# A change to a kernel

A Trainium2 kernel in raw Bass. Each change is traced through the code before it is run; then its result is given, and at the end why.

## The kernel

This version passes the check below. Parts that the changes do not touch are left out, as marked.

~~~python
from contextlib import ExitStack
import concourse.bass as bass
from concourse import mybir
F32 = mybir.dt.float32
F16 = mybir.dt.float16
I32 = mybir.dt.int32
ALU = mybir.AluOpType
ACT = mybir.ActivationFunctionType
AX_X = mybir.AxisListType.X
ds = bass.ds
def build(nc, x, W_q, W_k, W_v, qkv_w, qkv_b, out_w, out_b, gate_w, gate_b, sh_w1, sh_b1, sh_w2,
          sh_b2, ew1, eb1, ew2, eb2, out):
    NBATCH, SEQ, D = x.shape
    P = 128
    T = NBATCH * SEQ // P
    CB = SEQ // P
    E, _, I = ew1.shape
    NE = E + 1
    CH = I // P
    TOPK = 2
    BT = 2
    BR = BT * P
    NBLK = (TOPK * T * P + E * (BR - 1)) // BR
    LOOPED = (NBLK - 3) // 4
    REST = NBLK - 4 * LOOPED
# ... lines 26 to 28 left out
    RW = 2 * D + 2 * E
    ER = T * P + BR
# ... lines 31 to 34 left out
    NG = 4
    GT, GB = T // NG, NBATCH // NG
# ... lines 37 to 42 left out
    XS = 8.0
# ... lines 44 to 58 left out
    with ctx:
        def sb(name, shape, dt):
            return ctx.enter_context(nc.sbuf_tensor(name, shape, dt))
        def sem(name):
            return ctx.enter_context(nc.semaphore(name))
        xres = sb("xres", [P, T, D], F32)
        xn = sb("xn", [P, T, D], F32)
        hl = sb("hl", [P, T, RW], F16)
        xT = sb("xT", [P, T, 2 * P], F16)
# ... lines 68 to 79 left out
        ident16 = sb("ident16", [P, P], F16)
# ... lines 81 to 121 left out
        xg = sb("xg", [P, 4, 2 * BR], F16)
# ... lines 123 to 132 left out
        brow_i = sb("brow_i", [P, NBLK], I32)
# ... lines 134 to 147 left out
        bexp = sb("bexp", [P, NBLK, E], F32)
        bexpf = sb("bexpf", [P, NBLK], F32)
        bexp_i = sb("bexp_i", [P, NBLK], I32)
# ... lines 151 to 153 left out
        ps = ctx.enter_context(nc.psum_tensor("ps", [P, 8, 512], F32))
        rows_dram = nc.dram_tensor("rows0", [T * P, 2 * D], F16, kind="Internal").ap()
        y_dram = nc.dram_tensor("ysorted0", [NT * P, D], F32, kind="Internal").ap()
        region_dram = nc.dram_tensor("rows1", [E * ER + BR, RW], F16, kind="Internal").ap()
        ytok_dram = nc.dram_tensor("ytok1", [TOPK * T * P, D], F32, kind="Internal").ap()
        qk_dram = nc.dram_tensor("qk1", [2, HG, P, 2 * SEQ], F16, kind="Internal")
        erow = gy[:, :, :, :].rearrange("p v u d -> p (v u d)").bitcast(F16)[:, 0:4 * BT * RW].rearrange(
            "p (v t n) -> p v t n", v=4, t=BT)
        shifted = onerow[:, :, :, :, :].rearrange("p u c k n -> p (u c k n)").bitcast(F32)[:, 0:T * E].rearrange(
# ... lines 163 to 168 stand in the diff
            "p (v t n) -> p v t n", v=4, t=BT)[:, :, :, D:D + E]
        pad_dest = pad[:, :].bitcast(I32)[:, D:D + E]
        glog = cum[:, :, :].rearrange("p e t -> p (e t)")[:, 0:3 * GT * E].rearrange("p (t e) -> p t e", e=E)
# ... lines 172 to 190 left out
        ahi, alo = xg[:, 0, 0:SEQ], xg[:, 1, 0:SEQ]
        def part(at, n, dt=F32):
            return scratch[:, at:at + n].bitcast(dt) if dt != F32 else scratch[:, at:at + n]
# ... lines 194 to 197 left out
        grow = part(0, 8 * D, F16).rearrange("p (u n) -> p u n", u=8)
# ... lines 199 to 211 left out
        for at, n, b in ((B2, D, sh_b2), (BV, D, qkv_b[2 * D:3 * D]), (BO, D, out_b), (BQK, D, qkv_b[0:D]),
                         (BQK + D, D, qkv_b[D:2 * D]), (BG, E, gate_b)):
            rows = min(P, n)
# ... lines 215 to 217 left out
        x_in = [sem(f"x_in{g}") for g in range(NG)]
# ... lines 219 to 237 left out
        class Ln:
# ... lines 239 to 242 left out
            rstd = sem("ln_rstd")
            norm = sem("ln_norm")
            hi = sem("ln_hi")
# ... lines 246 to 252 stand in the diff
            stats = sem("n_stats")
            merge = sem("n_merge")
            var = sem("n_var")
# ... lines 256 to 259 left out
            lo = sem("n_lo")
            turned = sem("n_turned")
            xT = sem("n_xT")
        class Post:
# ... lines 264 to 269 left out
            lo = sem("p_lo")
            added = sem("p_added")
            turned = sem("p_turned")
            xT = sem("p_xT")
# ... lines 274 to 283 left out
            table = sem("p_table")
            padded = sem("p_padded")
            load = [sem(f"p_load{v}") for v in range(4)]
# ... lines 287 to 300 left out
        class Moe:
            def __init__(self, r):
                self.ahead = AHEAD[r]
                if r == 0:
# ... lines 305 to 307 left out
                    self.step = sem("m0_step")
# ... lines 309 to 313 left out
                    self.index = sem("m0_index")
                    self.tok = sem("m0_tok")
                    self.rows_out = sem("m0_rows_out")
                    self.rows = [sem(f"m0_rows{u}") for u in range(4)]
                    self.ygath = [sem(f"m0_ygath{u}") for u in range(4)]
                self.up = sem(f"m{r}_up")
                self.gelu = sem(f"m{r}_gelu")
                self.hi = sem(f"m{r}_hi")
# ... lines 322 to 338 stand in the diff
            return ps[:, 2 * (b % 2):2 * (b % 2) + 2, :]
        def gate_bank(b):
# ... lines 341 to 344 left out
        ROOTS = ps[:, 7, 0:2 * CB * 2].rearrange("p (t j) -> p t j", j=2)
        WB = ps[:, 0, :]
# ... lines 347 to 352 stand in the diff
            full = sem("t_full")
            hi = sem("t_hi")
# ... lines 355 to 371 left out
        AT = {"maxima1": 1, "back0": 1, "turn": 2, "QK": 4, "values": 5, "back1": 6, "maxima0": 9, "attn": 9, "out": 12}
# ... lines 373 to 408 left out
        LAST = NBATCH - 1
        def attention(start, body, end):
# ... lines 411 to 421 left out
            at, before = len(first) + len(second), second
            for b in range(NBATCH):
                output, ahead, project = b > 0, b < LAST, b < LAST - 1
                kinds = names(b, output, ahead, project, project)
                group = b // GB + 3 if b % GB == 1 and b < LAST - 2 else None
                split = sum(t <= CB * (b + 2) for t, _ in NEXT)
                body(b, b % 2, Body(b, at, kinds, last_fills(b - 1, before), group, split), output, ahead, project)
                at, before = at + len(kinds), kinds
# ... lines 430 to 433 left out
        TB = [ps[:, u, :].bitcast(F16) for u in range(2)]
        LB = [ps[:, 4 + u, :].bitcast(F16) for u in range(4)]
# ... lines 436 to 442 left out
        def group(ap, g):
            return ap[:, ds(GT * g, GT), :]
# ... lines 445 to 448 left out
        def laid_rows(par, r, last, at=0):
# ... lines 450 to 454 left out
        def block_rows(row):
            return region_dram[ds(row, BR), :].rearrange("(j p) n -> p j n", p=P)
# ... lines 457 to 460 left out
        def two(ap, t):
            return ap[:, ds(2 * t, 2), :]
        @block.sync
        def _(sp):
            sp.dma_start(batches(xrows, 0), batches(xd, 0)).then_inc(x_in[0], 16)
            for i, w in enumerate((W_q, W_k, W_v)):
                sp.dma_start(wnat[:, i, :], w).then_inc(wa_in, 16)
            for g in range(1, NG):
                sp.dma_start(batches(xrows, g), batches(xd, g)).then_inc(x_in[g], 16)
# ... lines 470 to 474 left out
            for at, n, rows, c, b in BIASES:
                sp.dma_start(bnat[0:rows, c:c + n // rows], b).then_inc(bias_in, 16)
# ... lines 477 to 480 left out
            def one(w, e):
                return w[ds(e, 1), :, :].rearrange("a p n -> (a p) n")
# ... lines 483 to 490 left out
            for at, n, rows, c, b in BIASES:
                for r, half in ((0, bhi), (1, blo)):
                    sp.dma_start(bt[r:r + 1, at:at + n], half[0:rows, c:c + n // rows]).then_inc(bias_rows, 16)
# ... lines 494 to 497 left out
            sp.dma_start(block_rows(E * ER), pads()).then_inc(Post.padded, 16)
            for par in range(2):
                sp.dma_start(laid_rows(par, 3, [[1, 2 * SEQ]]), fixed[:, :]).then_inc(fixed_in, 16)
            def store_rows():
                m, l = moe[0], Ln
# ... lines 503 to 518 stand in the diff
                    skip_runtime_bounds_check_because="VectorE kept it within 0 and that")[1]
            def load_blocks():
                sp.wait_ge(Post.table, 1)
                ends = registers(pad_i, 0, E, E * ER - BR)
                for x in range(E):
                    sp.dma_start(block_rows(ends[x]), pads()).then_inc(Post.padded, 16)
                sp.wait_ge(Post.padded, 16 * (E + 1))
                for n in range(TOPK * T - 4, TOPK * T):
# ... lines 527 to 535 stand in the diff
                with sp.Fori(1, LOOPED) as i:
                    rows = registers(brow_i, 4 * i, 4, E * ER)
                    for v in range(4):
                        fetch(4 * i + v, v, rows[v])
                rows = registers(brow_i, 4 * LOOPED, REST, E * ER)
                for v in range(REST):
                    fetch(4 * LOOPED + v, v, rows[v])
            def lay_high(b):
                sp.wait_ge(Att.hi, b + 1)
                for r in range(2):
                    sp.dma_start(laid_rows(b % 2, r, [[3 * SEQ, 2], [1, SEQ]]), qkhi[:, b % 2, :]).then_inc(Att.laid, 16)
            def lay_low(b):
                sp.wait_ge(Att.qk, b + 1)
                sp.dma_start(laid_rows(b % 2, 2, [[1, SEQ]]), qklo[:, b % 2, 0:SEQ]).then_inc(Att.laid, 16)
                sp.dma_start(laid_rows(b % 2, 0, [[1, SEQ]], at=SEQ), qklo[:, b % 2, SEQ:2 * SEQ]).then_inc(Att.laid, 16)
# ... lines 551 to 579 left out
            def load_results():
                m = moe[1]
                for u in range(4):
                    sp.wait_ge(m.y_out[u], 16 * BT * len(range(u, NBLK, 4)))
# ... lines 584 to 592 left out
            for first, n in STORES:
                sp.wait_ge(moe[1].last, added(CB * (first + n) // GC))
                sp.dma_start(od[:, ds(first, n), :], xrows[:, ds(first, n), :]).then_inc(stored, 16)
            sp.wait_ge(stored, 16 * len(STORES))
        @block.gpsimd
        def _(pool):
# ... lines 599 to 657 left out
            with pool.Fori(0, E // 2 - 1) as i:
                split_expert(2 * i, 1, 32 * (i + 1))
                split_expert(2 * i + 1, 0, 32 * (i + 2))
            pool.wait_ge(Ln.lo, NG)
            for g in range(NG):
                pool.tensor_tensor(group(xres, g), group(xres, g), group(xn, g), ALU.add).then_inc(Ln.added, 1)
# ... lines 664 to 669 left out
            def moe_rows():
                m = moe[0]
                for u in range(4):
                    pool.sem_inc(m.y_out[u], 16)
# ... lines 674 to 680 stand in the diff
                            pool.wait_ge(m.down, m.ahead + f - 6)
                        pool.indirect_dma_start(grow[:, BT * (f % 4) + t, :], None, rows_dram,
                                                bass.IndirectOffsetOnAxis(ap=tok_i[:, n:n + 1], axis=0))\
                            .then_inc(m.rows[f % 4], 16)
                pool.wait_ge(m.rows_out, 16 * NG)
                for f in range(NBLK):
                    fetch_rows(f)
                for u in range(4):
                    pool.wait_ge(m.y_out[u], 16 * (len(range(u, NBLK, 4)) + 1))
            m0 = moe[0]
            shared = m0.ahead + NBLK
            result = 2 + NBLK + m0.ahead
            RAMP = ((), ((m0.y, result + 1),), ((m0.gelu, shared + 3),), ((m0.y, result + 2),),
                    ((m0.gelu, shared + 4),), ((m0.y, result + 3),), (), ((m0.gelu, shared + 5),),
                    ((Next.lo, 1),), ((Next.turned, 1),), ((Next.xT, 1),), ((Att.full, 1),),
                    ((Att.hi, 1),), ((Att.qk, 1),), ((Next.norm, 2),), ((Next.lo, 2),),
                    ((Next.turned, 2),), ((Next.xT, 2),), ((Att.hi, 2),), ((Att.qk, 2),))
            GATHER_AT = {6: 7, 7: 16, 8: 44, 9: 50, 10: 57, 11: 64, 12: 121, 13: 126, 14: 133, 15: 140}
            BEHIND_ATTENTION = ((Att.prob, 253), (Att.prob, 254), (Att.prob, 255), (Att.prob, 256), (Att.pv, 64), (Att.oT, 32),
                                (Att.attn, 32), (Att.ahi, 16), (Att.alo, 16), (Att.done, 16), (Post.var, NG),
                                (Post.norm, NG), (Post.hi, NG), (Post.lo, NG), (Post.turned, 2), (Post.turned, 4))
# ... lines 702 to 708 left out
            def fetch_y(f):
                for c in range(CB):
                    for k in range(TOPK):
# ... lines 712 to 717 left out
                        pool.indirect_dma_start(gy[:, f % 4, TOPK * c + k, :], None, y_dram,
                                                bass.IndirectOffsetOnAxis(ap=slot_i[:, k, t:t + 1], axis=0))\
                            .then_inc(moe[0].ygath[f % 4], 16)
            def combine(f):
                pool.wait_ge(moe[0].ygath[f % 4], 64 * (f // 4 + 1))
# ... lines 723 to 726 left out
                pool.tensor_tensor(two(xres, f), two(xres, f), y[:, :, 0, :], ALU.add).then_inc(Next.combined, 1)
# ... lines 728 to 734 left out
            def next_rows(g):
                first, n = NEXT[g]
                pool.wait_ge(Next.lo, g)
# ... lines 738 to 746 left out
                pool.tensor_tensor(h[:, :, D:2 * D], xnb, h[:, :, 0:D], ALU.subtract).then_inc(Next.lo, 1)
# ... lines 748 to 754 left out
            def post_lo(g):
                pool.wait_ge(Post.hi, g + 1)
                h = group(hl, g)
                pool.tensor_tensor(h[:, :, D:2 * D], group(xn, g), h[:, :, 0:D], ALU.subtract).then_inc(Post.lo, 1)
# ... lines 759 to 784 left out
            def post_send(first, end):
                g = first // GT
                assert (end - 1) // GT == g
                pool.wait_ge(Post.lo, g + 1)
                pool.wait_ge(Post.slot, max(g, 1))
                for t in range(first, end):
                    for k in range(TOPK):
# ... lines 792 to 795 left out
                        pool.indirect_dma_start(
                            region_dram, bass.IndirectOffsetOnAxis(ap=slot_i[:, k, t:t + 1], axis=0),
                            hl[:, t, :], None).then_inc(moe[0].rows[n % 4], 16)
            def send_results():
                m = moe[1]
                most = pool.to_reg(TOPK * T * P - 1)
                for n in range(NBLK):
                    u = n % 4
                    pool.wait_ge(m.y, 2 + m.ahead + n + 1)
                    for t in range(BT):
                        if t and n + 3 < NBLK:
                            pool.wait_ge(m.up, m.ahead + n + 4)
# ... lines 808 to 815 left out
            pool.wait_ge(moe[0].ygath[1], 64)
# ... lines 817 to 819 left out
            pool.wait_ge(moe[0].last, 2)
            fetch_y(4)
            next_root(2)
            pool.wait_ge(moe[0].y, 2 + NBLK + NS)
            for g in range(3, len(NEXT)):
                first = NEXT[g][0] // CB
                for f in range(first, first + GB):
# ... lines 827 to 829 left out
                    if f + 1 < first + GB:
                        if f < 7:
                            pool.wait_ge(moe[0].last, 2 * (f - 2))
# ... lines 833 to 849 left out
            for g in range(1, NG):
                post_send(GT * g, GT * (g + 1))
            send_results()
        @block.tensor
        def _(pe):
# ... lines 855 to 870 stand in the diff
                        o = GATE[:, E * t:E * (t + 1)]
                        hi, lo = xT[:, t, 0:P], xT[:, t, P:2 * P]
                        mm(o, hi, gws[:, 0, :], True, False)
                        mm(o, hi, gws[:, 1, :], False, False)
# ... lines 875 to 886 stand in the diff
                def turn(b):
                    if b % GB == 0:
                        pe.wait_ge(x_in[b // GB], 16)
                    if b >= 1:
                        pe.wait_ge(Ln.xT, b)
                    for c in range(CB):
                        last = pe.transpose(TURNED_X[:, c * P:(c + 1) * P], xres[:, CB * b + c, :], ident32[:, :])
                    last.then_inc(Ln.turned, 1)
# ... lines 895 to 899 left out
                def other_weights():
                    pe.wait_ge(wnat_in, 5 * 16)
                    pe.wait_ge(Mix.kv, NBATCH - 1)
# ... lines 903 to 905 left out
                def project(b):
                    pe.wait_ge(Ln.xT, b + 1)
# ... lines 908 to 912 left out
                def mean(b):
# ... lines 914 to 917 left out
                    for c in range(CB):
                        at = CB * (b % 2) + c
# ... lines 920 to 943 left out
            def post_turn(o, b):
                pe.wait_ge(Post.lo, b // GB + 1)
                for c in range(CB):
                    for h in range(2):
                        at = c * 2 * P + h * P
                        last = pe.transpose(o[:, at:at + P], hl[:, 2 * b + c, h * D:(h + 1) * D], ident16[:, :])
                return last
            def post_logits(o, b):
                pe.wait_ge(Post.xT, b + 1)
                for c in range(CB):
                    on, t = o[:, E * c:E * (c + 1)], CB * b + c
                    hi, lo = xT[:, t, 0:P], xT[:, t, P:2 * P]
# ... lines 956 to 973 left out
            def moe_blocks(r):
# ... lines 975 to 980 left out
                def up(q, u, e, hi, lo):
# ... lines 982 to 990 left out
                    last.then_inc(m.up, 1)
                def down_routed(n, u, e):
                    pe.wait_ge(m.split, n + 1)
                    pe.wait_ge(m.y, m.ahead + n + 1)
                    for c in range(CH):
                        f = slice(c * D, (c + 1) * D)
                        whi, wlo = w2s[:, ds(e, 1), 0, f], w2s[:, ds(e, 1), 1, f]
                        for k, (h, w) in enumerate(((hhi, whi), (hlo, whi), (hhi, wlo))):
                            for t in range(BT):
                                at = c * BR + t * P
                                last = pe.matmul(YB[u % 2][:, t, :], h[:, u % 2, at:at + P], w,
                                                 start=(c, k, t) == (0, 0, 0), stop=(c, k, t) == (CH - 1, 2, BT - 1),
                                                 skip_group_check=True)
                    last.then_inc(m.down, 1)
                def up_shared(n):
                    up(turn_of(m, n), turn_of(m, n), E, two(xT, n)[:, :, 0:P], two(xT, n)[:, :, P:2 * P])
                def down_shared(n):
# ... lines 1008 to 1010 left out
                    for c in range(CH):
                        for t in range(BT):
                            at = c * BR + t * P
                            pe.matmul(YB[q % 2][:, t, :], h32[:, q % 2, at:at + P], w2f[:, c * D:(c + 1) * D],
                                      start=(c, t) == (0, 0), stop=False, skip_group_check=True)
                    for t in range(BT):
                        last = pe.matmul(YB[q % 2][:, t, :], ones16[:, :], bt[:, B2:B2 + D],
                                         start=False, stop=t == BT - 1, skip_group_check=True)
                    last.then_inc(m.down, 1)
                def number(g, u):
                    pe.wait_ge(m.onehot, g + 1)
                    pe.wait_ge(m.numbered, g + 1)
                    for c in range(4):
                        for k in range(TOPK):
# ... lines 1025 to 1042 stand in the diff
                    down_shared(0)
                    rank()
                    mm(IDX, zero16[:, :], zero16[:, 0:NT], True, False)
                    for n in range(1, m.ahead):
                        if n + 1 < m.ahead:
                            up_shared(n + 1)
                        if 4 <= n < 8:
# ... lines 1050 to 1057 stand in the diff
                def last_group_beside_shared():
                    g = NG - 1
                    pe.wait_ge(Post.xT, GB * g)
                    pe.wait_ge(Att.done, NBATCH)
                    up_shared(0)
                    up_shared(1)
                    for b in range(GB * g, NBATCH):
                        if b >= GB * g + 2:
                            pe.wait_ge(Post.xT, b - 1)
                        post_turn(TB[b % 2], b).then_inc(Post.turned, 1)
                    pe.wait_ge(Post.xT, NBATCH)
                    for b in range(GB * g, NBATCH):
                        last = post_logits(GATE3[:, CB * E * (b - GB * g):], b)
# ... lines 1071 to 1087 left out
                    last_group_beside_shared()
                def experts(n, k):
                    return nc.values_load_multi_w_load_instructions(
# ... lines 1091 to 1114 stand in the diff
                def weigh_loaded(f):
                    pe.wait_ge(*Post.y_landed[f])
                    if f >= NC // 2 + 2:
# ... lines 1118 to 1137 left out
            def next_turn(b):
                pe.wait_ge(Next.lo, b + 1)
# ... lines 1140 to 1144 left out
                last.then_inc(Next.turned, 1)
# ... lines 1146 to 1150 left out
            def turn_ahead(body, b):
                o = attn_fill(body, "turn").bitcast(F16)
                pe.wait_ge(Next.lo, body.split)
                for c in range(CB):
                    for h in range(2):
                        at = c * 2 * P + h * P
# ... lines 1157 to 1162 left out
            def project_on(o, b):
                pe.wait_ge(Next.xT, b + 1)
                hi, lo = two(xT, b)[:, :, 0:P], two(xT, b)[:, :, P:2 * P]
# ... lines 1166 to 1172 left out
            def values(body, b):
                o = attn_fill(body, "values")
                for c in range(CB):
                    t = 2 * b + c
                    hi, lo = xT[:, ds(t, 1), 0:P], xT[:, ds(t, 1), P:2 * P]
# ... lines 1178 to 1308 left out
                turn_back(body, b, 1)
                turn_attn(body, b)
                out_project(body, b)
# ... lines 1312 to 1318 stand in the diff
            attention(attn_start, attn_body, attn_end)
            moe_blocks(1)
        @block.scalar
        def _(act):
            def norm():
                l = Ln
                def scaled_rows(g):
                    act.wait_ge(l.rstd, 3)
                    for t in range(GT * g, GT * (g + 1)):
                        last = act.activation(xn[:, t, :], xres[:, t, :], ACT.Identity, bias=shift[:, t:t + 1],
                                              scale=rstd[:, t:t + 1])
                    last.then_inc(l.by_act, 1)
                def hi(g):
                    if g % 2:
# ... lines 1333 to 1355 stand in the diff
                    act.activation(two(xT32, b), TURNED_X.rearrange("p (c n) -> p c n", c=CB), ACT.Copy)\
                        .then_inc(Ln.xT, 1)
                def deviations():
                    act.wait_ge(Ln.var, 1)
                    act.activation(deviation[:, :], var[:, :], ACT.Sqrt, bias=epsq[:, 0:1], scale=SEQ * SEQ / D)\
                        .then_inc(Ln.by_act, 1)
                def sums(b):
# ... lines 1363 to 1366 left out
                    act.activation(qvs[:, b % 4, :, :, :], bank[:, :, 0:3:2, :], ACT.Copy)
                    for c in range(CB):
                        for j in range(2):
                            at = CB * (b % 2) + c
                            last = act.activation(junk[:, 4 * (b % 2) + 2 * c + j, :], qkv_bank(b, c)[:, j * D:(j + 1) * D],
                                                  ACT.Square, accum_out=ssq[:, b // 2 % 2, at, j:j + 1])
# ... lines 1373 to 1378 left out
                def other_weights():
# ... lines 1380 to 1382 left out
                    act.activation(wbT[:, 0, :], WB, ACT.Copy, scale=WS).then_inc(wT_hi, 1)
# ... lines 1384 to 1386 left out
                act.activation(wa32[:, :], ps[:, 0, 0:3 * D], ACT.Copy).then_inc(wa_made, 1)
                copy_x(2)
                for p in range(NBATCH // 2):
# ... lines 1390 to 1398 left out
                    if p == 1:
                        act.wait_ge(wnat_in, 5 * 16)
                        act.activation(gws[:, 0, :], gstage, ACT.Copy, scale=WS).then_inc(gate_split, 1)
# ... lines 1402 to 1407 left out
            def post_hi(g):
                act.wait_ge(Post.norm, g + 1)
                act.activation(group(hl, g)[:, :, 0:D], group(xn, g), ACT.Copy).then_inc(Post.hi, 1)
            def post_copy(o, b):
                act.activation(two(xT, b), o[:, 0:4 * P].rearrange("p (c f) -> p c f", c=CB), ACT.Copy)\
                    .then_inc(Post.xT, 1)
# ... lines 1414 to 1419 left out
            def post_exp(p):
                act.wait_ge(Post.shifted, p + 1)
                act.activation(part_of(prob, p), part_of(shifted, p), ACT.Exp, scale=1.0 / PS).then_inc(Post.exp, 1)
            def moe_blocks(r):
                m = moe[r]
                if r == 0:
                    act.wait_ge(m.shifted, 1)
                    act.activation(prob[:, :, :], prob[:, :, :], ACT.Exp, scale=1.0 / PS).then_inc(m.exp, 1)
                else:
                    post_std(NG - 1)
                def gelu(q, u, e):
                    act.wait_ge(m.up, q + 1)
                    for c in range(CH):
                        f = slice(c * BR, (c + 1) * BR)
                        last = act.activation(h32[:, u % 2, f], HB[u % 2][:, f], ACT.Gelu_apprx_tanh,
                                              bias=b1T[:, ds(e * CH + c, 1)], scale=1.0 / PS)
                    last.then_inc(m.gelu, 1)
                def gelu_shared(n):
                    q = turn_of(m, n)
                    if m.ahead <= n < m.ahead + 2:
                        act.wait_ge(m.split, NBLK - 1 + n - m.ahead)
# ... lines 1441 to 1443 left out
                def gelu_routed(n, u, e):
                    if isinstance(n, int) and n < 2:
# ... lines 1446 to 1448 left out
                    gelu(m.ahead + n, u, e)
                def experts(n, k):
# ... lines 1451 to 1459 stand in the diff
                    post_hi(NG - 1)
                    gelu_shared(0)
                    for b in range(first, NBATCH):
                        act.wait_ge(Post.turned, b - first + 1)
                        post_copy(TB[b % 2], b)
# ... lines 1465 to 1468 left out
                def number(g):
                    act.wait_ge(m.inblk, g + 1)
                    for c in range(4):
                        last = act.activation(oneblk[:, g % 2, c, :, :], oneblk[:, g % 2, c, :, :], ACT.Copy,
                                              scale=ids_c[:, 4 * g + c:4 * g + c + 1])
# ... lines 1474 to 1479 left out
                        gelu_shared(n)
                if r == 0:
# ... lines 1482 to 1493 stand in the diff
                                   scale=wtop[:, k, ds(T // 2 + t, 1)])
                with act.Fori(1, LOOPED) as i:
# ... lines 1496 to 1510 stand in the diff
            def next_hi(g):
                act.wait_ge(Next.norm, g + 1)
                act.activation(next_group(hl, g)[:, :, 0:D], xnb[:, 0:NEXT[g][1], :], ACT.Copy).then_inc(Next.hi, 1)
            def next_copy(b):
                act.wait_ge(Next.turned, b + 1)
                act.activation(two(xT, b), TB[b][:, 0:4 * P].rearrange("p (c f) -> p c f", c=CB),
                               ACT.Copy).then_inc(Next.xT, 1)
# ... lines 1518 to 1520 left out
            def copy_ahead(body, b):
                _, o = attn_full(body, "turn")
                act.activation(two(xT, b), o.bitcast(F16)[:, 0:4 * P].rearrange("p (c f) -> p c f", c=CB),
                               ACT.Copy).then_inc(Next.xT, 1)
            def qk_hi(body, b):
# ... lines 1526 to 1528 left out
                act.activation(qkhi[:, b % 2, :], o, ACT.Copy).then_inc(Att.hi, 1)
            def max_rows(body, jp):
                _, o = attn_full(body, f"maxima{jp}")
                act.activation(mrow[:, jp, :], o[0:8, 0:SEQ], ACT.Copy, scale=-1.0 / KX).then_inc(Att.mrow, 1)
# ... lines 1533 to 1545 left out
            def sums_out(b, jp):
                act.wait_ge(Att.pv, 4 * b + 2 * jp + 2)
                act.activation(oT[:, jp, :], ps[:, 4, :], ACT.Copy).then_inc(Att.oT, 1)
            def attn_hi(body):
                _, o = attn_full(body, "attn")
                act.activation(ahi, o[:, 0:SEQ], ACT.Copy, scale=XS).then_inc(Att.ahi, 1)
# ... lines 1552 to 1610 left out
        def _(dve):
# ... lines 1612 to 1615 left out
            def tile_stats(b):
                for c in range(CB):
                    last = dve.bn_stats(stats[:, ds(2 * b + c, 1), :], xres[:, ds(2 * b + c, 1), :])
                last.then_inc(Ln.stats, 1)
# ... lines 1620 to 1625 left out
            def merge_moments(n):
                dve.tensor_tensor(mean[:, :], stats[:, :, 1], stats[:, :, 4], ALU.add)
                dve.tensor_tensor(var[:, :], stats[:, :, 2], stats[:, :, 5], ALU.add)
                dve.tensor_tensor(gap[:, :], stats[:, :, 1], stats[:, :, 4], ALU.subtract).then_inc(Ln.merge, 1)
                dve.wait_ge(Ln.merge, 2 * n + 1)
                dve.tensor_scalar(mean[:, :], mean[:, :], 0.5, None, ALU.mult)
                dve.tensor_tensor(gap[:, :], gap[:, :], gap[:, :], ALU.mult).then_inc(Ln.merge, 1)
                dve.wait_ge(Ln.merge, 2 * n + 2)
                dve.scalar_tensor_tensor(var[:, :], gap[:, :], D / 4.0, var[:, :], ALU.mult, ALU.add).then_inc(Ln.var, 1)
            def norm():
                l = Ln
                dve.wait_ge(l.stats, 2 * NBATCH)
# ... lines 1638 to 1643 left out
                def norm_rows(g):
                    for t in range(GT * g, GT * (g + 1)):
                        last = dve.tensor_scalar(xn[:, t, :], xres[:, t, :], mean[:, t:t + 1], rstd[:, t:t + 1],
                                                 ALU.subtract, ALU.mult)
# ... lines 1648 to 1666 stand in the diff
                    dve.tensor_scalar(least[:, :], deviation[:, :], 1e-12 / SEQ, None, ALU.mult).then_inc(Ln.rstd, 1)
                def products(b):
                    dve.wait_ge(Mix.ssq, b + 1)
                    dve.tensor_tensor(kv[:, b % 4, :, :], qkv_banks(b)[:, :, D:2 * D], qvs[:, b % 4, :, 1, :], ALU.mult)\
                        .then_inc(Mix.kv, 1)
                def invert(p):
                    ts = slice(2 * CB * p, 2 * CB * (p + 1))
                    dve.wait_ge(Mix.std, p + 1)
                    if p == 0:
                        dve.wait_ge(Ln.rstd, 1)
# ... lines 1677 to 1701 left out
                for g in range(NG):
                    dve.wait_ge(x_in[g], 16)
# ... lines 1704 to 1707 left out
                dve.wait_ge(Ln.stats, NBATCH)
# ... lines 1709 to 1742 left out
            class Route:
# ... lines 1744 to 1830 left out
                def table():
# ... lines 1832 to 1899 left out
            def moe_blocks(r):
# ... lines 1901 to 2001 left out
                def experts(n, k):
                    return nc.values_load_multi_w_load_instructions(
                        bexp_i[0:1, ds(n, k)], engines=[mybir.EngineType.DVE], min_val=0, max_val=E - 1,
                        skip_runtime_bounds_check_because="VectorE kept it within 0 and E - 1")[1]
# ... lines 2006 to 2027 left out
                def gathered():
# ... lines 2029 to 2031 left out
                    with dve.Fori(0, LOOPED) as i:
                        es = experts(4 * i, 4)
# ... lines 2034 to 2037 left out
                    es = experts(4 * LOOPED, REST)
# ... lines 2039 to 2043 left out
                def scattered():
                    es = experts(0, 1)
# ... lines 2046 to 2048 left out
                    def four(i):
                        es = experts(4 * i, 5)
# ... lines 2051 to 2058 left out
                    es = experts(4 * LOOPED, REST)
# ... lines 2060 to 2300 left out
~~~

## The check

Each version is built for the chip and then run in the instruction-level simulator with its race detector on. The run must end, and the outputs must be finite and agree with the reference within bounds. A version can fail by a data race, a semaphore race, a deadlock, NaN or inf, wrong values, a read of memory that it has not written, or a refusal by the build. The simulator fills memory that was never written with NaN and refuses most reads of bytes that still belong to an earlier tile.

## Change 1, to the kernel above

~~~diff
--- before.py
+++ after.py
@@ -163,6 +163,7 @@
             "p (t e) -> p t e", t=T)
         bdone = onerow[:, :, :, :, :].rearrange("p u c k n -> p (u c k n)").bitcast(F32)[
             :, T * E:T * E + NBLK * E].rearrange("p (n e) -> p n e", n=NBLK)
+        hlc = hl[:, :, :].rearrange("p t n -> p (t n)")[:, 0:T * 2 * D].rearrange("p (t n) -> p t n", t=T)
         hl_dest = hl[:, :, :].rearrange("p t n -> p (t n)").bitcast(I32).rearrange(
             "p (t n) -> p t n", t=T)[:, :, D:D + E]
         erow_dest = gy[:, :, :, :].rearrange("p v u d -> p (v u d)").bitcast(I32)[:, 0:2 * BT * RW].rearrange(
@@ -246,7 +247,6 @@
             lo = sem("ln_lo")
             turned = sem("ln_turned")
             xT = sem("ln_xT")
-            xTv = sem("ln_xTv")
             added = sem("ln_added")
         class Next:
             combined = sem("n_combined")
@@ -322,17 +322,9 @@
                 self.split = sem(f"m{r}_split")
                 self.down = sem(f"m{r}_down")
                 self.y = sem(f"m{r}_y")
-                self.turn = sem(f"m{r}_turn")
-                self.xg = sem(f"m{r}_xg")
                 self.y_out = [sem(f"m{r}_y_out{u}") for u in range(4)]
                 self.half = sem(f"m{r}_half")
                 self.last = sem(f"m{r}_last")
-        VBATCH = (NBATCH - 7, NBATCH - 5, NBATCH - 3, NBATCH - 1)
-        SBATCH = [b for b in range(NBATCH) if b not in VBATCH]
-        def copied(b):
-            if b in VBATCH:
-                return Ln.xTv, VBATCH.index(b) + 1
-            return Ln.xT, NBATCH + SBATCH.index(b) + 1
         def qkv_bank(b, c):
             return ps[:, 2 * (b % 2) + c, :]
         def qkv_banks(b):
@@ -347,6 +339,13 @@
         B1 = ps[:, 1, 0:NE * CH]
         wb32 = yst[:, 0:2, :, :].rearrange("p u t d -> p (u t d)")
         moe = [Moe(r) for r in range(2)]
+        xg_laid = [sem(f"xg_laid{u}") for u in range(4)]
+        def gathered_rows(n, u):
+            return xg_laid[u], 16 * BT * (n // 4 + 1)
+        def loaded_rows(n, u):
+            return xg_laid[u], 16 * BT * len(range(u, NBLK, 4)) + 16 * (n // 4 + 1)
+        def turned_rows(u):
+            return xg[:, u, :].rearrange("p (h r) -> p h r", h=2)
         def landed(n):
             return moe[0].rows[n % 4], 16 * (BT * len(range(n % 4, NBLK, 4)) + n // 4 + 1)
         class Att:
@@ -503,16 +502,30 @@
                 rows = rows_dram.rearrange("(t p) n -> p t n", p=P)
                 for g in range(NG):
                     sp.wait_ge(l.lo, g + 1)
-                    sp.dma_start(group(rows, g), group(hl, g)[:, :, 0:2 * D]).then_inc(m.rows_out, 16)
+                    sp.dma_start_transpose(group(xT, g).rearrange("p t (h r) -> p (t h) r", h=2),
+                                           group(hlc, g).rearrange("p t n -> p (t n)")).then_inc(x_in[g], 16)
+                    sp.dma_start(group(rows, g), group(hlc, g)).then_inc(m.rows_out, 16)
                 ys = y_dram.rearrange("(n k p) d -> p n k d", p=P, k=BT)
                 def store(n, u):
                     sp.wait_ge(m.y, 2 + m.ahead + n + 1)
                     sp.dma_start(ys[:, ds(n, 1), :, :], yst[:, u:u + 1, :, :]).then_inc(m.y_out[u], 16)
-                with sp.Fori(0, LOOPED) as i:
+                def lay(n, u, i):
+                    if not (isinstance(n, int) and n < 4):
+                        sp.wait_ge(m.up, m.ahead + n - 3)
+                    sp.wait_ge(m.rows[u], 16 * BT * (i + 1))
+                    for t in range(BT):
+                        sp.dma_start_transpose(turned_rows(u)[:, :, t * P:(t + 1) * P], grow[:, BT * u + t, :])\
+                            .then_inc(xg_laid[u], 16)
+                for u in range(4):
+                    lay(u, u, 0)
+                with sp.Fori(0, LOOPED - 1) as i:
                     for u in range(4):
+                        lay(4 * i + 4 + u, u, i + 1)
                         store(4 * i + u, u)
-                for u in range(REST):
-                    store(4 * LOOPED + u, u)
+                for n in range(4 * (LOOPED - 1), NBLK):
+                    if n + 4 < NBLK:
+                        lay(n + 4, n % 4, n // 4 + 1)
+                    store(n, n % 4)
             def registers(tile, n, k, most):
                 return nc.values_load_multi_w_load_instructions(
                     tile[0:1, ds(n, k)], engines=[mybir.EngineType.SP], min_val=0, max_val=most,
@@ -527,9 +540,10 @@
                     sp.wait_ge(*landed(n))
                 def fetch(n, v, row):
                     if not (isinstance(n, int) and n < 4):
-                        sp.wait_ge(moe[1].turn, n - 3)
+                        sp.wait_ge(moe[1].up, moe[1].ahead + n - 3)
                         sp.wait_ge(Post.didx, n - 3)
-                    sp.dma_start(erow[:, v, :, :], block_rows(row)).then_inc(Post.load[v], 16)
+                    sp.dma_start_transpose(turned_rows(v), region_dram[ds(row, BR), 0:2 * D]).then_inc(xg_laid[v], 16)
+                    sp.dma_start(erow[:, v, :, 2 * D:RW], block_rows(row)[:, :, 2 * D:RW]).then_inc(Post.load[v], 16)
                 rows = registers(brow_i, 0, 4, E * ER)
                 for v in range(4):
                     fetch(v, v, rows[v])
@@ -674,7 +688,7 @@
                 pool.wait_ge(m.tok, 1)
                 def fetch_rows(f):
                     if f >= 4:
-                        pool.wait_ge(m.turn, f - 3)
+                        pool.wait_ge(*gathered_rows(f - 4, f % 4))
                     for t in range(BT):
                         n = BT * f + t
                         if t and f > 6:
@@ -855,16 +869,7 @@
             def mm(o, a, b, start, stop):
                 return pe.matmul(o, a, b, start=start, stop=stop)
             pe.wait_ge(const_made, 1)
-            def norm_turns():
-                l = Ln
-                def turn(b, u, g):
-                    pe.wait_ge(l.lo, g + 1)
-                    for c in range(CB):
-                        for h in range(2):
-                            o = c * 2 * P + h * P
-                            last = pe.transpose(LB[u][:, o:o + P],
-                                                hl[:, 2 * b + c, h * D:(h + 1) * D], ident16[:, :])
-                    last.then_inc(l.turned, 1)
+            def norm_logits():
                 def logits(b):
                     for c in range(CB):
                         t = 2 * b + c
@@ -875,12 +880,9 @@
                         mm(o, lo, gws[:, 0, :], False, False)
                         last = mm(o, cXS[:, 0:P], bt[:, BG:BG + E], False, True)
                     return last
-                for b in range(GB):
-                    turn(b, b, 0)
                 for b in range(NBATCH):
-                    pe.wait_ge(*copied(b))
-                    if b + GB < NBATCH:
-                        turn(b + GB, b % GB, b // GB + 1)
+                    if b % GB == 0:
+                        pe.wait_ge(x_in[b // GB], 2 * 16)
                     last = logits(b)
                 last.then_inc(moe[0].logits, 1)
             def mix():
@@ -1025,18 +1027,6 @@
                             last = mm(IDX, onerow[:, u, c, k, :], oneblk[:, u, c, k, :], False, False)
                     last.then_inc(m.index, 1)
                 pe.wait_ge(ewt_used, 1)
-                def turn(n, u, i):
-                    if r == 0:
-                        pe.wait_ge(m.rows[u], 16 * BT * (i + 1))
-                    else:
-                        pe.wait_ge(Post.load[u], 16 * (i + 1))
-                    for h in range(2):
-                        for t in range(BT):
-                            o = h * BR + t * P
-                            f = slice(h * D, (h + 1) * D)
-                            last = pe.transpose(TB[u % 2][:, o:o + P],
-                                                grow[:, BT * u + t, f] if r == 0 else erow[:, u, t, f], ident16[:, :])
-                    last.then_inc(m.turn, 1)
                 def inverse_beside_shared():
                     up_shared(0)
                     up_shared(1)
@@ -1050,8 +1040,6 @@
                             number(2 * n - 7, 1)
                         if n == 7:
                             mm(IDX, zero16[:, :], zero16[:, 0:NT], False, True).then_inc(m.index, 1)
-                        if n == m.ahead - 1:
-                            turn(0, 0, 0)
                         down_shared(n)
                         if 3 <= n < 7:
                             number(2 * n - 6, 0)
@@ -1091,24 +1079,18 @@
                         bexp_i[0:1, ds(n, k)], engines=[mybir.EngineType.PE], min_val=0, max_val=E - 1,
                         skip_runtime_bounds_check_because="VectorE kept it within 0 and E - 1")[1]
                 def up_routed(n, u, e):
-                    pe.wait_ge(m.xg, n + 1)
+                    pe.wait_ge(*(gathered_rows if r == 0 else loaded_rows)(n, u))
                     up(m.ahead + n, u, e, xg[:, u, 0:BR], xg[:, u, BR:2 * BR])
-                if r == 1:
-                    turn(0, 0, 0)
-                turn(1, 1, 0)
                 pe.wait_ge(ewt_used, NE)
                 es = list(experts(0, 4))
                 up_routed(0, 0, es[0])
-                turn(2, 2, 0)
                 up_routed(1, 1, es[1])
                 for n in range(NBLK):
                     if n + 2 < NBLK:
                         up_routed(n + 2, (n + 2) % 4, es[(n + 2) % 8])
-                    if n + 3 < NBLK:
-                        turn(n + 3, (n + 3) % 4, (n + 3) // 4)
-                        if (n + 3) % 4 == 0:
-                            at = (n + 3) % 8
-                            es[at:at + 4] = experts(n + 3, min(4, NBLK - n - 3))
+                    if n + 3 < NBLK and (n + 3) % 4 == 0:
+                        at = (n + 3) % 8
+                        es[at:at + 4] = experts(n + 3, min(4, NBLK - n - 3))
                     down_routed(n, n % 4, es[n % 8])
                     if n + 2 >= NBLK:
                         up_shared(m.ahead + n + 2 - NBLK)
@@ -1312,7 +1294,7 @@
             mix()
             pe.wait_ge(gate_split, 2)
             pe.wait_ge(bias_rows, 2 * 16 * len(BIASES))
-            norm_turns()
+            norm_logits()
             moe_blocks(0)
             pe.wait_ge(slots_made, 1)
             pe.wait_ge(moe[0].y, 2 + NBLK + NS)
@@ -1333,23 +1315,15 @@
                         act.wait_ge(l.by_act, g // 2 + 3)
                     else:
                         act.wait_ge(l.norm, g // 2 + 1)
-                    act.activation(group(hl, g)[:, :, 0:D], group(xn, g), ACT.Copy, scale=XS).then_inc(l.hi, 1)
-                def copy_out(b):
-                    act.wait_ge(l.turned, NBATCH + b + 1)
-                    act.activation(two(xT, b), LB[b % GB][:, 0:4 * P].rearrange("p (c f) -> p c f", c=CB),
-                                   ACT.Copy).then_inc(l.xT, 1)
+                    act.activation(group(hlc, g)[:, :, 0:D], group(xn, g), ACT.Copy, scale=XS).then_inc(l.hi, 1)
                 act.wait_ge(l.var, 2)
                 act.activation(rstd[:, :], var[:, :], ACT.Sqrt, bias=eps[:, 0:1], scale=1.0 / D).then_inc(l.by_act, 1)
                 scaled_rows(1)
                 hi(0)
                 hi(1)
                 scaled_rows(3)
-                for g in range(2, NG):
-                    hi(g)
-                    for b in range(GB * (g - 2), GB * (g - 1)):
-                        copy_out(b)
-                for b in SBATCH[2 * GB:]:
-                    copy_out(b)
+                hi(2)
+                hi(3)
             def mix():
                 def copy_x(b):
                     act.wait_ge(Ln.turned, b + 1)
@@ -1451,9 +1425,6 @@
                     return nc.values_load_multi_w_load_instructions(
                         bexp_i[0:1, ds(n, k)], engines=[mybir.EngineType.Activation], min_val=0, max_val=E - 1,
                         skip_runtime_bounds_check_because="VectorE kept it within 0 and E - 1")[1]
-                def copy_out(n, u):
-                    act.wait_ge(m.turn, n + 1)
-                    act.activation(xg[:, u, :], TB[u % 2][:, 0:2 * BR], ACT.Copy).then_inc(m.xg, 1)
                 act.activation(warm[:, :], eps[:, 0:1], ACT.Gelu_apprx_tanh)
                 def last_group_beside_shared():
                     first = GB * (NG - 1)
@@ -1482,12 +1453,9 @@
                     inverse_beside_shared()
                 else:
                     last_group_beside_shared()
-                copy_out(0, 0)
-                copy_out(1, 1)
                 es = experts(0, 4)
                 gelu_routed(0, 0, es[0])
                 for u in range(1, 4):
-                    copy_out(u + 1, (u + 1) % 4)
                     gelu_routed(u, u, es[u])
                 def weight_diagonal(k, t):
                     act.activation(wdiag[:, k, ds(t, 1), :].rearrange("p a d -> p (a d)"), ident32[:, :], ACT.Copy,
@@ -1496,15 +1464,12 @@
                     es = experts(4 * i, 4)
                     for u in range(4):
                         n = 4 * i + u
-                        copy_out(n + 1, (u + 1) % 4)
                         gelu_routed(n, u, es[u])
                         if r == 1:
                             weight_diagonal(u % 2, 2 * (i - 1) + u // 2)
                 es = experts(4 * LOOPED, REST)
                 for u in range(REST):
                     n = 4 * LOOPED + u
-                    if u + 1 < REST:
-                        copy_out(n + 1, u + 1)
                     gelu_routed(n, u, es[u])
                 for n in range(m.ahead, NS):
                     gelu_shared(n)
@@ -1648,19 +1613,13 @@
                     last.then_inc(l.norm, 1)
                 def lo(g):
                     dve.wait_ge(l.hi, g + 1)
-                    h = group(hl, g)
+                    h = group(hlc, g)
                     dve.scalar_tensor_tensor(h[:, :, D:2 * D], group(xn, g), XS, h[:, :, 0:D],
                                              ALU.mult, ALU.subtract).then_inc(l.lo, 1)
-                def copy_out(b):
-                    dve.wait_ge(l.turned, NBATCH + b + 1)
-                    dve.tensor_copy(two(xT, b), LB[b % GB][:, 0:4 * P].rearrange("p (c f) -> p c f", c=CB))\
-                        .then_inc(l.xTv, 1)
                 norm_rows(0)
                 norm_rows(2)
                 for g in range(NG):
                     lo(g)
-                for b in VBATCH:
-                    copy_out(b)
             def mix():
                 def scales():
                     dve.wait_ge(Ln.by_act, 1)
~~~

### Trace

1. Hunks in order.
   - `hlc`: a compact F16 view over the front bytes of `hl`.
   - `Ln.xTv`, `m.turn`, `m.xg` and `copied` go; `xg_laid[0..3]`, `gathered_rows`, `loaded_rows` and `turned_rows` arrive.
   - SP `store_rows`: four transposes `hlc`→`xT` on `x_in[g]`, `rows_out` from `hlc`, and `lay` (transposes `grow`→`xg`) mixed with `store`.
   - SP `fetch`: a transpose `region_dram`→`xg`, plus the tail columns of `erow`.
   - Pool `fetch_rows`: waits on `gathered_rows`.
   - PE: `norm_turns` becomes `norm_logits`; `turn` goes; `up_routed` waits on `xg_laid`.
   - ACT and DVE: every `copy_out` of norm and of the routed blocks goes; `hi` and `lo` use `hlc`.

2. Sizes. `Att.done` 16 and `Att.pv` 64 at four per batch give NBATCH 16. SEQ is 256, since `ahi` is SEQ wide and transposes fill 2·P per batch. So T=32, CB=2, GT=8, GB=4. D=128, since `h * D` slices turn into P partitions. E is not printed; E=8 as a trial gives NBLK=(8192+2040)//256=39, LOOPED=9, REST=3.

3. Norm transpose shapes. The source `group(hlc, g)` merges to [128, 8·256=2048], contiguous because `hlc` has pitch 2D; with `hl`'s pitch RW it could not merge. The destination `group(xT, g)` becomes [128, 16, 128]. Source column (2t+h)·128+p goes to out[p, 2t+h, r], which is `xT[p, t, h*128+r]`. The old copy put tile c, half h at `c*2P+h*P`. Layouts agree. Elements are 2 bytes, the destination is SBUF, the issuer is SP: the Trainium skill's "DMA Transpose" rules (HWDGE only, partition multiple of 16, 32-byte alignment) hold for the slice offsets. Base addresses are not printed.

4. Does compact `hlc` break another reader of `hl`? ACT `hi` and DVE `lo` both write `hlc`; both SP DMAs read it. The Next phase uses pitch RW, with new writes to `hl` first. `rows_dram` stays [.., 2D]. The Next writes come after pool's gathers, which wait `rows_out` 64, and after PE's `x_in` 32. This closes.

5. `x_in[g]` is reused: 16 for the load, 32 after the transpose. Can an early wait for 16 be met by the second DMA? The transpose follows `l.lo` g+1. DVE reaches `lo` only after `l.stats` 2*NBATCH, the second set of statistics over the mixed `xres`, and after its own `wait_ge(x_in[g], 16)`. PE's `turn(b)` wait for 16 feeds the mixing of every batch. So the first 16 is complete and consumed. PE's wait `2 * 16` needs both full counts. No mixed count is possible.

6. Old contents of `xT`. `xT32` may share those bytes and PE reads it in `project(b)`. Those reads feed `sums` and `products`, then the mixed rows, the second statistics and `lo`. The transpose is behind them. PE's gate banks are behind `l.lo` through SP exactly as they were behind it directly, and `l.hi` 1 puts ACT's mix reads earlier too, on a strict FIFO.

7. `lay` counts. Block n puts 2·16=32 on `xg_laid[n%4]`. `gathered_rows(0)`=32, `gathered_rows(17)`=160, `gathered_rows(38)`=320. Slot 2 has blocks 2..38, ten of them, 320. Could two DMAs on one semaphore fill each other's count, as the DMA page warns? Waits ask for the sum of all issued: block n+4 is issued only after `m.up` ≥ ahead+n+1, and PE raises that only after its own wait for block n. Pool is the other waiter: block n+4's `lay` also waits `m.rows`, which pool supplies after its wait. This closes.

8. Trips of the SP loop. Prologue lays 0..3. Trip i=0 lays 4..7 and stores 0..3; i=3 lays 16..19 and stores 12..15; i=7 lays 32..35 and stores 28..31. The tail n=32..38 lays 36, 37, 38 with i=9 (`m.rows` 320) and stores 32..38. Every block appears once.

9. Is there a cycle? `lay(n+4)` sits behind `store(n-1)`, so it needs the result of n-1, plus `up` of n and the gather. The gather's second half wants `m.down` ≥ ahead+n-2, thus down of n-3. PE wants `lay(n+4)` at iteration n+2, before `down_routed(n+2)`; downs through n+1 are already issued. The y of n+4 needs `store(n)`, which needs nothing later than `lay(n+4)`. At the start, blocks 0..3 need only gathers after `rows_out`, already issued by SP. No cycle.

10. WAR on `xg` and `grow`. `m.up` ≥ ahead+n-3 counts `up` index ahead+n-4, the last reader of the slot, and matmuls complete in order. Pool overwrites `grow` slot f%4 only after both transposes of f-4. Layout: t*P inside h*BR, the same as `h * BR + t * P`. The first lay of each slot needs `tok`, hence routing finished; an unseen alias on `xg` cannot be judged.

11. Round 1. `region_dram[ds(row, BR), 0:2*D]` is [256,256] and goes to [128,2,256], hi rows then lo rows. The count is 32·10+16(n//4+1) for slot 0, one DMA per block, reused after `moe[1].up`. `ahi` and `alo` sit in xg 0 and 1; the first fetch follows `landed` of the last rows, so all output projections feeding `Post.lo` are done. The DRAM rows are ordered by `landed` and `Post.padded` as before.

12. `erow` now receives only 2D:RW. Its printed reader `erow_dest` takes I32 columns D:D+E, which are F16 2D:2D+2E=RW, exactly the loaded part. The PE reader of columns 0:2D is removed. `Post.didx` n-3 still guards the slot.

13. Do two transpose streams overlap? The DMA page says they corrupt each other silently. All printed transposes are on SP; pool's indirect DMAs do not transpose. One stream only.

14. Removed waits. Formerly `m.xg` ≥ n+1 also meant gelu of n-2 was done, since ACT ran `copy_out(n)` after it. Does `up` still know `HB[u % 2]` is free? Its head is left out. `up_shared` runs through the same function without any `m.xg` wait and alternates the same banks, so `up` must carry its own gelu wait for those; whether that wait covers routed blocks is in unseen lines, though `up` takes the common count q. `gelu_routed` guards likewise are partly hidden, and the removed copies waited on transposes rather than on readers of `h32`.

15. Weighing: layouts, counts, trips and the transpose stream agree. The riskiest new access is the transpose into `xg[:, u]` over a live slot, closed by `sp.wait_ge(m.up, m.ahead + n - 3)`. Left over are the hidden guards on `HB` and `h32`, hidden aliases, and builder acceptance of a transpose from a register-held DRAM row. The forecast is a pass.

Verdict before the run: it passes the check (chance of passing: 74 in 100).

### Result

The version failed with a data race.

~~~text
RaceCondition: Single-core race (core 0)
READ(bexp_i) without proper synchronization with prior op WRITE(bexp_i) which is DVE instruction #250, but this READ is only synchronized with DVE instructions through #246.
Prior Instruction I-17772 : DVE TensorScalarPtr wait:S[m0_step]>=28 out=[dt.int32@bexp_i_set:[[39, 128], [1, 39]]] in=[dt.float32@bexpf_set:[[39, 128], [1, 39]], 7] op0=AluOpType.min reverse0=False op1=AluOpType.bypass reverse1=False apply_transpose=False is_tensor_scalar_addr=False is_scalar_tensor_tensor=False is_tensor_tensor_scan=False negate_second_output=False  update:S[m0_step]++1
Current Instruction I-15475 : ACT TensorLoad out=[R[Activation_tmp_load_bexp_i_15471], R[Activation_tmp_load_bexp_i_15472], R[Activation_tmp_load_bexp_i_15473], R[Activation_tmp_load_bexp_i_15474]] in=[dt.int32@bexp_i_set:[[39, 1], [1, 4]]] 
~~~

## Trying a fix

The message sets ACT's four-register load of `bexp_i`, which is `experts(0, 4)`, against DVE's write of the [39] entries, instruction #250; the load is ordered only after #246. The `m0_step` values belong to the write. Before the change `copy_out(0, 0)` and `copy_out(1, 1)` stood ahead of that load and waited on `m.turn`, raised by PE after `m.rows`, which Pool raises after `m.tok`. Deleting them leaves the load ahead of the first `m.up` wait. On PE too, deleting its turns leaves `experts(0, 4)` ahead of `up_routed`. That the table write precedes `m.tok`, and in round 1 `Post.table`, is likely. A repair can put both initial loads behind the gathered or loaded rows. For ACT, `m.up` at `m.ahead + 1` restores the whole old PE prefix and is a wait its first gelu makes anyway.

~~~diff
--- before.py
+++ after.py
@@ -1083,4 +1083,5 @@
                     up(m.ahead + n, u, e, xg[:, u, 0:BR], xg[:, u, BR:2 * BR])
                 pe.wait_ge(ewt_used, NE)
+                pe.wait_ge(*(gathered_rows if r == 0 else loaded_rows)(0, 0))
                 es = list(experts(0, 4))
                 up_routed(0, 0, es[0])
@@ -1454,4 +1455,5 @@
                 else:
                     last_group_beside_shared()
+                act.wait_ge(m.up, m.ahead + 1)
                 es = experts(0, 4)
                 gelu_routed(0, 0, es[0])
~~~

PE now reads `bexp_i` only after `xg_laid[0]`, hence after the rows and the table, and ACT reads it after PE's first routed `up`. Neither wait is new to its engine: `up_routed(0)` and `gelu(m.ahead)` already ask for those counts, so no cycle should arise. What remains is a second fault behind this one: the hidden gelu guard in `up`, an alias of `xg`, or a round 1 ordering that the deleted turns carried. Chance of passing: 70 in 100.

The patched version passed the check.

The run confirms that the two waits together cure the race; the patched version was not run on a chip. Neither wait was tested alone, so PE's is not proven necessary. The cause's "ahead of the first `m.up` wait" is false: `gelu_shared` waits on `m.up` earlier, and only the first routed wait comes after the load. The places of the table write before `m.tok` and `Post.table` are guesses at left-out lines. That ACT's wait "restores the whole old PE prefix" is also false: `copy_out(1, 1)` waited for the turn of block 1, hence for `m.rows[1]`, while `m.up` at `m.ahead + 1` implies only the rows of block 0.

## Why change 1 failed

The rule comes from the message: a read must be synchronized with the prior write on another engine. Before the change, ACT's `copy_out` calls and PE's `turn` calls stood ahead of both loads, and ACT's waits carried that order although they served other buffers. The message names only ACT's load.

The Trainium skill's architecture page calls unsynced access by independent engines a real hazard. A chip could load stale expert numbers and select wrong `b1T` columns; whether the timing would lose is not run.

The trace in hindsight. Step 14 went wrong. It took up the removed waits but asked only about `HB[u % 2]` and `h32`, and treated `m.xg` and `m.turn` as guards of those buffers alone. It did not look at the next surviving statement on ACT, `es = experts(0, 4)`, which reads `bexp_i` into registers. The ordering of that read with DVE was assumed.

On PE, `pe.wait_ge(ewt_used, NE)` by its name concerns weights, not the table. SP's loader in round 1 kept its printed guard, `sp.wait_ge(Post.table, 1)`, but it reads `pad_i` and `brow_i`, not `bexp_i`.

The step 2 trial of E=8 giving NBLK=39 agrees with the 39 entries in the message. The recounted `xg_laid` values in steps 7 and 11 also hold, and the patched version waits on that semaphore ahead of PE's load. Step 15 repeated the omission when it listed the leftovers.

To carry over. When a wait or a block containing one is deleted, check every later read and write on that engine, register loads of index tables included, for the order it inherited through the chain behind that wait, and check what other engines order through the signals that follow it.
